# Extra clock-raising matmuls on the tensor engine, at the start and through the attention-value phase

A Trainium2 kernel in raw Bass, reviewed for correctness before it was run.

## The reference

~~~python
import numpy as np
import jax
import jax.numpy as jnp
def _softmax(x, axis=-1):
    return jax.nn.softmax(x, axis=axis)
def _gelu(x):
    return jax.nn.gelu(x, approximate=True)
def _silu(x):
    return jax.nn.silu(x)
def _sigmoid(x):
    return jax.nn.sigmoid(x)
def _layernorm(x, axis=-1, eps=1e-05):
    m = jnp.mean(x, axis=axis, keepdims=True)
    v = jnp.var(x, axis=axis, keepdims=True)
    return (x - m) / jnp.sqrt(v + eps)
def _scatter_add(tgt, idx, src, axis=0):
    return tgt.at[idx].add(src)
def _segment_sum(src, seg, n):
    return jax.ops.segment_sum(src, seg, n)
kernel_name = 'mk_vit_tower_cls_d1_tok_img1024_r4_c891e0'
def setup_inputs(seed: int=0):
    np.random.seed(seed)
    _w = jnp.asarray
    def _rec_inputs():
        import jax
        import jax.numpy as jnp
        _rk = jax.random.key(seed)
        x = -0.000348323 + 0.999952 * jax.random.normal(jax.random.fold_in(_rk, 1), (8, 3, 128, 128), jnp.float32)
        cls_tok = 0.02 * jax.random.normal(jax.random.fold_in(_rk, 5), (1, 1, 256), jnp.float32)
        return (x, cls_tok)
    x, cls_tok = _rec_inputs()
    def _L0_tok_setup():
        import jax, jax.numpy as jnp
        import numpy as np
        from jax import lax
        PATCH = 16
        key = jax.random.key(seed)
        k1, k2 = jax.random.split(key)
        B, C, IMG, HID = (32, 3, 96, 256)
        inputs = jax.random.normal(k1, (B, C, IMG, IMG), dtype=jnp.float32)
        flat = C * PATCH * PATCH
        W = jax.random.normal(k2, (flat, HID), dtype=jnp.float32) / np.sqrt(flat)
        return {'inputs': inputs, 'W': W}
    _L0_tok_all = _L0_tok_setup()
    _L0_tok_in = {k: v for k, v in _L0_tok_all.items() if k in ('W',)}
    del _L0_tok_all
    def _L0_attn_setup():
        import math
        import jax, jax.numpy as jnp
        import numpy as np
        B, S, D, H = (4, 256, 256, 16)
        HD = D // H
        EPS = 1e-05
        def _sinusoidal_encodings(length, d):
            pos = jnp.arange(length, dtype=jnp.float32)
            inv_freq = 1.0 / 10000.0 ** (jnp.arange(0.0, d, 2.0) / d)
            angles = pos[:, None] * inv_freq[None, :]
            enc = jnp.zeros((length, d), dtype=jnp.float32)
            enc = enc.at[:, 0::2].set(jnp.sin(angles))
            enc = enc.at[:, 1::2].set(jnp.cos(angles))
            return enc
        def _relative_shift(emb):
            b, h, l1, l2 = emb.shape
            padded = jnp.concatenate([jnp.zeros((b, h, l1, 1), emb.dtype), emb], axis=-1)
            padded = padded.reshape(b, h, l2 + 1, l1)
            return padded[:, :, 1:, :].reshape(b, h, l1, l2)
        key = jax.random.key(seed)
        ks = jax.random.split(key, 12)
        s = 0.02
        inp = {'x': jax.random.normal(ks[0], (B, S, D), dtype=jnp.float32), 'Wq': jax.random.normal(ks[1], (D, D), dtype=jnp.float32) * s, 'bq': jnp.zeros((D,), jnp.float32), 'Wk': jax.random.normal(ks[2], (D, D), dtype=jnp.float32) * s, 'bk': jnp.zeros((D,), jnp.float32), 'Wv': jax.random.normal(ks[3], (D, D), dtype=jnp.float32) * s, 'bv': jnp.zeros((D,), jnp.float32), 'Wpos': jax.random.normal(ks[4], (D, D), dtype=jnp.float32) * s, 'Wf': jax.random.normal(ks[5], (D, D), dtype=jnp.float32) * s, 'bf': jnp.zeros((D,), jnp.float32), 'u': jax.random.normal(ks[6], (H, HD), dtype=jnp.float32) * s, 'v': jax.random.normal(ks[7], (H, HD), dtype=jnp.float32) * s, 'gamma': jnp.ones((D,), jnp.float32), 'beta': jnp.zeros((D,), jnp.float32)}
        return inp
    _L0_attn_all = _L0_attn_setup()
    _L0_attn_in = {k: v for k, v in _L0_attn_all.items() if k in ('Wq', 'bq', 'Wk', 'bk', 'Wv', 'bv', 'Wpos', 'Wf', 'bf', 'u', 'v', 'gamma', 'beta')}
    del _L0_attn_all
    def _L0_ffn_setup():
        import jax, jax.numpy as jnp
        import numpy as np
        E, K, D = (8, 2, 256)
        B, S = (2, 1024)
        def _layernorm(x, g, b, eps=1e-06):
            m = jnp.mean(x, axis=-1, keepdims=True)
            v = jnp.var(x, axis=-1, keepdims=True)
            return (x - m) * jax.lax.rsqrt(v + eps) * g + b
        key = jax.random.key(seed)
        ks = jax.random.split(key, 6)
        n = lambda k, shape, scale: jax.random.normal(k, shape, jnp.float32) * scale
        return {'x': n(ks[0], (B, S, D), 1.0), 'gate_w': n(ks[1], (D, E), 0.02), 'w1': n(ks[2], (E, D, 2 * D), 0.02), 'b1': jnp.zeros((E, 2 * D), jnp.float32), 'w2': n(ks[3], (E, 2 * D, D), 0.02), 'b2': jnp.zeros((E, D), jnp.float32), 'ln_g': jnp.ones((E, D), jnp.float32), 'ln_b': jnp.zeros((E, D), jnp.float32)}
    _L0_ffn_all = _L0_ffn_setup()
    _L0_ffn_in = {k: v for k, v in _L0_ffn_all.items() if k in ('gate_w', 'w1', 'b1', 'w2', 'b2', 'ln_g', 'ln_b')}
    del _L0_ffn_all
    return {'x': x, 'cls_tok': cls_tok, 'L0_tok_W': _L0_tok_in['W'], 'L0_attn_Wq': _L0_attn_in['Wq'], 'L0_attn_bq': _L0_attn_in['bq'], 'L0_attn_Wk': _L0_attn_in['Wk'], 'L0_attn_bk': _L0_attn_in['bk'], 'L0_attn_Wv': _L0_attn_in['Wv'], 'L0_attn_bv': _L0_attn_in['bv'], 'L0_attn_Wpos': _L0_attn_in['Wpos'], 'L0_attn_Wf': _L0_attn_in['Wf'], 'L0_attn_bf': _L0_attn_in['bf'], 'L0_attn_u': _L0_attn_in['u'], 'L0_attn_v': _L0_attn_in['v'], 'L0_attn_gamma': _L0_attn_in['gamma'], 'L0_attn_beta': _L0_attn_in['beta'], 'L0_ffn_gate_w': _L0_ffn_in['gate_w'], 'L0_ffn_w1': _L0_ffn_in['w1'], 'L0_ffn_b1': _L0_ffn_in['b1'], 'L0_ffn_w2': _L0_ffn_in['w2'], 'L0_ffn_b2': _L0_ffn_in['b2'], 'L0_ffn_ln_g': _L0_ffn_in['ln_g'], 'L0_ffn_ln_b': _L0_ffn_in['ln_b']}
def reference(x, cls_tok, L0_tok_W, L0_attn_Wq, L0_attn_bq, L0_attn_Wk, L0_attn_bk, L0_attn_Wv, L0_attn_bv, L0_attn_Wpos, L0_attn_Wf, L0_attn_bf, L0_attn_u, L0_attn_v, L0_attn_gamma, L0_attn_beta, L0_ffn_gate_w, L0_ffn_w1, L0_ffn_b1, L0_ffn_w2, L0_ffn_b2, L0_ffn_ln_g, L0_ffn_ln_b):
    import jax
    import jax.numpy as jnp
    def _L0_tok_ref(inputs, W):
        import jax, jax.numpy as jnp
        import numpy as np
        from jax import lax
        PATCH = 16
        B, C, H, Wimg = inputs.shape
        patches = lax.conv_general_dilated_patches(inputs, filter_shape=[PATCH, PATCH], window_strides=[PATCH, PATCH], padding='VALID', dimension_numbers=('NCHW', 'HWIO', 'NCHW'))
        patches = patches.reshape(B, -1, C * PATCH * PATCH)
        return jnp.einsum('bnf,fh->bnh', patches, W)
    def _L0_attn_ref(x, Wq, bq, Wk, bk, Wv, bv, Wpos, Wf, bf, u, v, gamma, beta):
        import math
        import jax, jax.numpy as jnp
        import numpy as np
        B, S, D, H = (4, 256, 256, 16)
        HD = D // H
        EPS = 1e-05
        def _sinusoidal_encodings(length, d):
            pos = jnp.arange(length, dtype=jnp.float32)
            inv_freq = 1.0 / 10000.0 ** (jnp.arange(0.0, d, 2.0) / d)
            angles = pos[:, None] * inv_freq[None, :]
            enc = jnp.zeros((length, d), dtype=jnp.float32)
            enc = enc.at[:, 0::2].set(jnp.sin(angles))
            enc = enc.at[:, 1::2].set(jnp.cos(angles))
            return enc
        def _relative_shift(emb):
            b, h, l1, l2 = emb.shape
            padded = jnp.concatenate([jnp.zeros((b, h, l1, 1), emb.dtype), emb], axis=-1)
            padded = padded.reshape(b, h, l2 + 1, l1)
            return padded[:, :, 1:, :].reshape(b, h, l1, l2)
        b, s, d = x.shape
        mu = jnp.mean(x, axis=-1, keepdims=True)
        var = jnp.mean((x - mu) ** 2, axis=-1, keepdims=True)
        xn = (x - mu) * jax.lax.rsqrt(var + EPS) * gamma + beta
        pe = _sinusoidal_encodings(s, d)
        q = (xn @ Wq + bq).reshape(b, s, H, HD)
        k = (xn @ Wk + bk).reshape(b, s, H, HD)
        val = (xn @ Wv + bv).reshape(b, s, H, HD)
        p = (pe @ Wpos).reshape(s, H, HD)
        AC = jnp.einsum('bihd,bjhd->bhij', q + u, k)
        BD = jnp.einsum('bihd,jhd->bhij', q + v, p)
        BD = _relative_shift(BD)
        attn = jax.nn.softmax((AC + BD) / math.sqrt(d), axis=-1)
        out = jnp.einsum('bhij,bjhd->bihd', attn, val).reshape(b, s, d)
        out = out @ Wf + bf
        return out
    def _L0_ffn_ref(x, gate_w, w1, b1, w2, b2, ln_g, ln_b):
        import jax, jax.numpy as jnp
        import numpy as np
        E, K, D = (8, 2, 256)
        B, S = (2, 1024)
        def _layernorm(x, g, b, eps=1e-06):
            m = jnp.mean(x, axis=-1, keepdims=True)
            v = jnp.var(x, axis=-1, keepdims=True)
            return (x - m) * jax.lax.rsqrt(v + eps) * g + b
        orig_shape = x.shape
        xt = x.reshape(-1, orig_shape[-1])
        scores = xt @ gate_w
        ew, ei = jax.lax.top_k(scores, K)
        ew = jax.nn.softmax(ew, axis=-1)
        mask = ei[None, :, :] == jnp.arange(E)[:, None, None]
        wE = jnp.sum(ew[None, :, :] * mask, axis=-1)
        h = jax.nn.gelu(jnp.einsum('td,edf->etf', xt, w1) + b1[:, None, :], approximate=False)
        o = jnp.einsum('etf,efd->etd', h, w2) + b2[:, None, :]
        y = _layernorm(xt[None, :, :] + o, ln_g[:, None, :], ln_b[:, None, :])
        out = jnp.einsum('et,etd->td', wE, y)
        return out.reshape(orig_shape)
    h = _L0_tok_ref(x, L0_tok_W)
    h = jnp.concatenate([jnp.broadcast_to(cls_tok, (h.shape[0], 1, h.shape[2])), h], axis=1)
    h = h + _L0_attn_ref(_layernorm(h, axis=-1), L0_attn_Wq, L0_attn_bq, L0_attn_Wk, L0_attn_bk, L0_attn_Wv, L0_attn_bv, L0_attn_Wpos, L0_attn_Wf, L0_attn_bf, L0_attn_u, L0_attn_v, L0_attn_gamma, L0_attn_beta)
    h = h + _L0_ffn_ref(_layernorm(h, axis=-1), L0_ffn_gate_w, L0_ffn_w1, L0_ffn_b1, L0_ffn_w2, L0_ffn_b2, L0_ffn_ln_g, L0_ffn_ln_b)
    return h
_drawn_inputs = setup_inputs
def setup_inputs(seed=0):
    import zlib
    import numpy as np
    out = dict(_drawn_inputs(seed))
    spreads = {'L0_attn_bq': (0.0, 0.8),
     'L0_attn_bk': (0.0, 2.0),
     'L0_attn_bv': (0.0, 0.1),
     'L0_attn_bf': (0.0, 0.1),
     'L0_attn_gamma': (1.0, 0.6),
     'L0_attn_beta': (0.0, 0.532),
     'L0_ffn_b1': (0.0, 0.8),
     'L0_ffn_b2': (0.0, 0.1),
     'L0_ffn_ln_g': (1.0, 0.2),
     'L0_ffn_ln_b': (0.0, 0.1)}
    factors = {'cls_tok': 3.651,
     'L0_attn_Wq': 8.0,
     'L0_attn_Wk': 8.0,
     'L0_attn_Wpos': 8.0,
     'L0_attn_u': 45.07,
     'L0_attn_v': 64.0}
    for name, (base, spread) in spreads.items():
        noise = np.random.default_rng([zlib.crc32(name.encode()), seed]).standard_normal(out[name].shape)
        drawn = base * np.exp(spread * noise) if base else spread * noise
        out[name] = jnp.asarray(drawn.astype(out[name].dtype))
    for name, factor in factors.items():
        out[name] = (out[name] * factor).astype(out[name].dtype)
    return out
~~~

## The kernel before

This version passed the check below.

Parts that the change does not touch are left out, as marked.

~~~python
from contextlib import ExitStack
import concourse.bass as bass
from concourse import mybir
F32 = mybir.dt.float32
F32R = mybir.dt.float32r
U32 = mybir.dt.uint32
ALU = mybir.AluOpType
ACT = mybir.ActivationFunctionType
AX = mybir.AxisListType.X
P = 128
B = 8
NP = 64
S = NP + 1
D = 256
DC = D // P
H = 16
HD = D // H
QH = 4
NQ = H // QH
T = B * NP // P
FP = 3 * 16 * 16
KP = FP // P
E = 8
F = 2 * D
FC = F // P
HALF = B + T // 2 * P
NT = 2 * HALF
EPS = 1e-5
EPS_FFN = 1e-6
QC = QH * S
# ... lines 31 to 66 left out
PARAMS = ["bq", "bk", "bv", "u", "v", "gamma", "beta"]
def build(nc, consts, params, xp, cls_tok, tok_w, wq, wk, wv, wpos, wf, bf, gate_w, w1, b1t, w2, b2,
          ln_g, ln_b, out, at):
    with ExitStack() as ctx:
        def sb(name, shape, dt=F32):
            return ctx.enter_context(nc.sbuf_tensor(name, shape, dt))
        def sem(name):
            return ctx.enter_context(nc.semaphore(name))
        C = sb("C", [P, consts.shape[1]])
# ... lines 76 to 78 left out
        PAR = sb("PAR", [P, len(PARAMS) * DC])
# ... lines 80 to 174 left out
        with nc.sbuf_tensor("arena", [P, kq_n + pt_n + 2 * (em_n + 2 * sc_n + H * NP)], F32) as arena:
# ... lines 176 to 188 left out
        HIGH = T * P + B
# ... lines 190 to 193 left out
        psum = ctx.enter_context(nc.psum_tensor("psum", [P, 8, 512], F32))
        scratch = nc.dram_tensor("shift_scratch", [T * P * (S + 1) * H], F32, kind="Internal")
# ... lines 196 to 797 left out
                norm2_scale(n)
            norm2(T - 1)
            norm2(T)
            norm2_scale(T - 1)
            norm2_scale(T)
            for n in range(T - 2, T + 1):
                tx_low(n)
            def hsplit(e, p, m):
                dve.wait_ge(sems["gelu"], 2 * (FC * e + m + 1))
                if not isinstance(e, int) or e >= 2:
                    dve.wait_ge(sems["o_ps"], (T + 1) * (e - 1))
                nc.vector.tensor_tensor(hid_lh[:, p, m, T * P:HIGH], hid[:, m, 0:B],
                                        hid_lh[:, p, m, HIGH:HIGH + B].bitcast(F32), ALU.subtract)\
                    .then_inc(sems["hsplit"], 1)
                nc.vector.tensor_tensor(hid_lh[:, p, m, 0:T * P].rearrange("p (a n) -> p a n", a=2),
                                        hid[:, m, :].rearrange("p (a n) -> p a n", a=2)[:, :, B:],
                                        hid_lh[:, p, m, HIGH:].bitcast(F32)
                                        .rearrange("p (a n) -> p a n", a=2)[:, :, B:], ALU.subtract)\
                    .then_inc(sems["hsplit"], 1)
            dve.wait_ge(sems["gate_ps"], 1)
            nc.vector.tensor_copy(gate[:, 0:T, :], psum[:, 7, 0:T * E].rearrange("p (t n) -> p t n", t=T))\
                .then_inc(sems["gate_sb"], 1)
            nc.vector.tensor_copy(gate[0:B, T, :], psum[0:B, 7, T * E:(T + 1) * E]).then_inc(sems["gate_sb"], 1)
            dve.wait_ge(sems["gate_sb"], 2)
            for n in range(T + 1):
                nc.vector.max(top[:, n, :], gate[:, n, :]).then_inc(sems["tops"], 1)
            dve.wait_ge(sems["tops"], T + 1)
            for n in range(T + 1):
                nc.vector.max_index(top_at[:, n, :], top[:, n, :], gate[:, n, :]).then_inc(sems["tops"], 1)
            nc.vector.tensor_tensor(tw[:, :, 0], top[:, :, 1], top[:, :, 0], ALU.subtract).then_inc(sems["diff"], 1)
            dve.wait_ge(sems["tops"], 2 * (T + 1))
            link(nc.vector.tensor_copy(top_atf[:, :, :], top_at[:, :, 0:2]))
            for k in range(2):
                link(nc.vector.tensor_tensor(pick[:, k, :, :], const("iota").unsqueeze(1).to_broadcast([P, T + 1, E]),
                                             top_atf[:, :, k:k + 1].to_broadcast([P, T + 1, E]), ALU.is_equal))
            hsplit(0, 0, 0)
            dve.wait_ge(sems["dexp"], 1)
            link(nc.vector.tensor_scalar(tw[:, :, 2], tw[:, :, 1], 1.0, None, ALU.add))
            link(nc.vector.reciprocal(tw[:, :, 3], tw[:, :, 2]))
            link(nc.vector.tensor_tensor(tw[:, :, 2], tw[:, :, 3], tw[:, :, 1], ALU.mult))
            for k in range(2):
                link(nc.vector.tensor_tensor(pick[:, k, :, :], pick[:, k, :, :],
                                             tw[:, :, 3 - k:4 - k].to_broadcast([P, T + 1, E]), ALU.mult))
            nc.vector.tensor_tensor(wE[:, :, :], pick[:, 0, :, :], pick[:, 1, :, :], ALU.add).then_inc(sems["wE"], 1)
            dve.wait_ge(sems["wE"], 1)
            nc.vector.tensor_scalar(wE_d[:, :, :], wE[:, :, :], float(D) ** 0.5, None, ALU.mult).then_inc(sems["wE"], 1)
            def residual(e, p, t):
                last = isinstance(e, int) and e == E - 1
                dve.wait_ge(sems["o_ps"], (T + 1) * e + t + (2 if last else 1))
                if t == 0:
                    dve.wait_ge(sems["xb"], e + 1)
                nc.vector.scalar_tensor_tensor(res[:, p, t, :], psum[:, 4 + t % 2, 0:D], 1.0, xb[:, p, t, :],
                                               ALU.mult, ALU.add, accum_out=res_sum[:, p, t:t + 1])\
                    .then_inc(sems["r"], 1)
                dve.wait_ge(sems["r"], T * e + t + 1)
                nc.vector.tensor_scalar(neg_mean[:, p, t:t + 1], res_sum[:, p, t:t + 1], -1.0 / D, None, ALU.mult)\
                    .then_inc(sems["negm"], 1)
            def add_expert(e, p, t, n=None):
                if n is None:
                    n = T * e + t
                if t == 0:
                    dve.wait_ge(sems["escale"], 3 * e + 3)
                if not isinstance(n, int) or n >= 1:
                    dve.wait_ge(sems["p2"], n)
                nc.vector.scalar_tensor_tensor(scaled[:, :], res[:, p, t, :], neg_mean[:, p, t:t + 1],
                                               g_rows[:, bass.ds(e, 1), :].rearrange("p o d -> p (o d)"),
                                               ALU.add, ALU.mult).then_inc(sems["scaled"], 1)
                dve.wait_ge(sems["scaled"], n + 1)
                nc.vector.scalar_tensor_tensor(acc[:, t, :], scaled[:, :], e_scale[:, p, t:t + 1], acc[:, t, :],
                                               ALU.mult, ALU.add).then_inc(sems["p2"], 1)
            for m in range(1, FC):
                if m == FC - 1:
                    dve.wait_ge(sems["wET_ps"], 1)
                    nc.vector.tensor_copy(wET[:, :, :], psum[0:E, 7, 0:T * P].rearrange("p (t n) -> p t n", t=T))\
                        .then_inc(sems["wET"], 1)
                hsplit(0, 0, m)
            def start_acc(t):
                dve.wait_ge(sems["lnb_ps"], t + 1)
                nc.vector.tensor_tensor(acc[:, t, :], psum[:, 6 + t % 2, 0:D], h_tok[:, t, :], ALU.add)\
                    .then_inc(sems["acc0"], 1)
            def class_rows():
                dve.wait_ge(sems["wcol_ps"], 1)
                nc.vector.tensor_tensor_reduce(wcol_x[:, :], psum[0:E * B, 7, D:D + E], const("expert", E * B), 1.0, 0.0,
                                               ALU.mult, ALU.add, wcol[:, :]).then_inc(sems["wsel"], 1)
                dve.wait_ge(sems["wsel"], 1)
                nc.vector.tensor_scalar(wsel[:, :], const("imageof", E * B), wcol[:, :], None, ALU.mult)\
                    .then_inc(sems["wsel"], 1)
                dve.wait_ge(s_clsrows, 16 * 3)
                nc.vector.tensor_tensor(x_cls[:, :], psum[0:E * B, 7, 0:D], b2_cls[:, :], ALU.add)\
                    .then_inc(sems["x_cls"], 1)
            def slot(e, p, k):
                for m in range(FC):
                    hsplit(e + 1, 1 - p, m)
                    if isinstance(e, int) and e == 0 and m < 2:
                        start_acc(2 * m)
                        start_acc(2 * m + 1)
                    residual(e, p, m)
                    if not isinstance(e, int) or e >= 1:
                        add_expert(e - 1, 1 - p, m)
                    if isinstance(e, int) and e == 0 and m == 2:
                        class_rows()
            slot(0, 0, 0)
            dve.wait_ge(s_g, 16)
            with dve.Fori(0, 2) as i:
                slot(2 * i + 1, 1, i)
                slot(2 * i + 2, 0, i + 1)
            for e in range(5, E - 1):
                slot(e, e % 2, e // 2)
            e, p = E - 1, (E - 1) % 2
            for t in range(T):
                if t < 2:
                    add_expert(e - 1, 1 - p, t)
                residual(e, p, t)
            for t in range(2):
                add_expert(e, p, t, T * (E - 2) + 2 + t)
            dve.wait_ge(sems["o_cls"], 16 * 2 * E)
            dve.wait_ge(sems["x_cls"], 1)
            link(nc.vector.tensor_tensor(r_cls[:, :], o_cls[:, 0, :], o_cls[:, 1, :], ALU.add))
            link(nc.vector.tensor_tensor(r_cls[:, :], r_cls[:, :], x_cls[:, :], ALU.add))
            link(nc.vector.bn_stats(stats[0:E * B, T, :], r_cls[:, :]))
            link(nc.vector.bn_aggr(mv[0:E * B, T, :], stats[0:E * B, T, :]))
            nc.vector.tensor_scalar(cls_small[:, 3:4], mv[0:E * B, T, 1:2], EPS_FFN, None, ALU.add)\
                .then_inc(sems["cls_var"], 1)
            link(nc.vector.scalar_tensor_tensor(r_cls[:, :], r_cls[:, :], mv[0:E * B, T, 0:1], g_cls[:, :],
                                                ALU.subtract, ALU.mult))
            dve.wait_ge(sems["last_acc"], 1)
            dve.wait_ge(sems["escale"], 3 * e + 6)
            add_expert(e, p, 2, T * (E - 2) + 4)
            dve.wait_ge(sems["cls_rs"], 1)
            nc.vector.scalar_tensor_tensor(r_cls[:, :], r_cls[:, :], cls_small[:, 4:5], lnb_cls[:, :],
                                           ALU.mult, ALU.add).then_inc(sems["y_cls"], 1)
            dve.wait_ge(sems["clsout_ps"], 1)
            nc.vector.tensor_tensor(acc_cls[:, :], psum[0:B, 7, 0:D], h_cls[:, :], ALU.add).then_inc(sems["clsout"], 1)
        @block.tensor
        def _(pe):
            mm = nc.tensor.matmul
            def raise_clock(n, bank, c0=0):
                for _ in range(n):
                    mm(psum[:, bank, c0:c0 + P], ones[:, :], ones[:, :], start=True, stop=True)
            pe.wait_ge(sems["ones"], 1)
            raise_clock(8, 7)
            def embed(t):
                pe.wait_ge(s_xp[t], 16)
                if t == T - 1:
                    pe.wait_ge(sems["p_quad"], DC)
                for k in range(KP):
                    if t == 0 and k % (KP // 2) == 0:
                        pe.wait_ge(s_wtok[k // (KP // 2)], 16)
                    last = mm(psum[:, t, 0:D], xp_sb[:, t, k * P:(k + 1) * P], w_tok[:, k, :],
                              start=(k == 0), stop=(k == KP - 1))
                last.then_inc(sems["hps"], 1)
            def turn_xn(t):
                p = t % 2
                pe.wait_ge(sems["xn"], t + 2)
                if t == 1:
                    pe.wait_ge(sems["xnT"], DC)
                if t >= 2:
                    pe.wait_ge(sems["k_ev"], 2 * (t - 1))
                for k in range(DC):
                    last = nc.tensor.transpose(psum[:, 4 + p, k * P:(k + 1) * P], xn[:, t, k * P:(k + 1) * P], ident)
                last.then_inc(sems["tz"], 1)
            def content(t):
                pe.wait_ge(sems["k_quad"], 4 * (t + 1))
                if t + 1 < T:
                    pe.wait_ge(sems["emb_a"], 2 * (t + 2))
                    pe.wait_ge(sems["emb_v"], 2 * (t + 2))
                else:
                    pe.wait_ge(sems["added"], t)
                for q in range(NQ):
                    rows = slice((q % 2) * NP, (q % 2 + 1) * NP)
                    for i in range(2):
                        last = mm(psum[i * NP:(i + 1) * NP, q, 0:QC],
                                  quT[rows, q // 2, t * P + i * NP:t * P + (i + 1) * NP],
                                  k_quad[rows, 2 * t + i, q // 2, :, :].rearrange("p h s -> p (h s)"),
                                  start=True, stop=True)
                last.then_inc(sems["ac_ps"], 1)
            def qkv(t):
                p = t % 2
                pe.wait_ge(sems["xnT"], DC * (t + 2))
                if t == 0:
                    pe.wait_ge(sems["q0_ev"], 2 * DC)
                    pe.wait_ge(sems["k0_ev"], DC)
                else:
                    pe.wait_ge(sems["q_ev"], 4 * t)
                for g in range(DC):
                    for k in range(DC):
                        last = mm(psum[:, 6, g * P:(g + 1) * P], w_q[:, k, g * P:(g + 1) * P], xnT[:, p, k, :, 0, :],
                                  start=(k == 0), stop=(k == DC - 1))
                last.then_inc(sems["qps"], 1)
                if t >= 2:
                    content(t - 2)
                for g in range(DC):
                    for k in range(DC):
                        last = mm(psum[:, 4 + p, (2 + g) * P:(3 + g) * P], w_k[:, k, g * P:(g + 1) * P],
                                  xnT[:, p, k, :, 0, :], start=(k == 0), stop=(k == DC - 1))
                last.then_inc(sems["kps"], 1)
                if t + 1 < T:
                    turn_xn(t + 1)
                if t == 0:
                    pe.wait_ge(sems["v0_ev"], 1)
                else:
                    pe.wait_ge(sems["v_ev"], t)
                for i in range(2):
                    for k in range(DC):
                        both = xnT[:, p, k, i, :, :].rearrange("p a s -> p (a s)")
                        last = mm(psum[:, 7, i * D:(i + 1) * D], both, w_v[:, k, :], start=(k == 0), stop=(k == DC - 1))
                last.then_inc(sems["vps"], 1)
            def positions(t):
                pe.wait_ge(sems["q_ev"], 4 * (t + 1))
                if t >= 2:
                    pe.wait_ge(sems["added"], t - 1)
                for q in range(NQ):
                    if t == 0:
                        pe.wait_ge(sems["hsb"], T)
                    elif q < 2:
                        pe.wait_ge(sems["emb_a"], 2 * (t - 1) + q + 1)
                    else:
                        pe.wait_ge(sems["emb_v"], 2 * (t - 1) + q - 1)
                    rows = slice((q % 2) * NP, (q % 2 + 1) * NP)
                    mm(psum[:, q, 0:QC], qvT[rows, q // 2, t * P:(t + 1) * P],
                       p_quad[rows, q // 2, :, :].rearrange("p h s -> p (h s)"), start=True, stop=True)\
                        .then_inc(sems["emb_ps"], 1)
            embed(0)
            embed(1)
            pe.wait_ge(s_const, 16)
            pe.wait_ge(s_wp, 16)
            pe_T = const("pe")
            for g in range(DC):
                for k in range(DC):
                    last = mm(psum[:, T - 1, D + g * S:D + (g + 1) * S], w_p[:, k, g * P:(g + 1) * P],
                              pe_T[:, k * S:(k + 1) * S], start=(k == 0), stop=(k == DC - 1))
            last.then_inc(sems["pos_ps"], 1)
            pe.wait_ge(sems["xn"], 1)
            for k in range(DC):
                last = nc.tensor.transpose(psum[:, 5, k * B:(k + 1) * B], xn_cls[:, k * P:(k + 1) * P],
                                           ident[0:B, 0:B])
            last.then_inc(sems["tz"], 1)
            embed(2)
            turn_xn(0)
            pe.wait_ge(s_wqk, 32)
            pe.wait_ge(sems["xnT"], DC)
            for c, w in enumerate((w_q, w_k)):
                for g in range(DC):
                    for k in range(DC):
                        last = mm(psum[:, 6, (c * DC + g) * B:(c * DC + g + 1) * B], w[:, k, g * P:(g + 1) * P],
                                  xnT_cls[:, k, :], start=(k == 0), stop=(k == DC - 1))
            last.then_inc(sems["cls_qk"], 1)
            pe.wait_ge(s_wv, 16)
            for k in range(DC):
                last = mm(psum[0:H, 7, 0:D], xnT_cls[:, k, 0:1].to_broadcast([P, H]), w_v[:, k, :],
                          start=(k == 0), stop=(k == DC - 1))
            last.then_inc(sems["cls_v"], 1)
            embed(3)
            def class_content():
                pe.wait_ge(sems["z_spread"], 2 * DC)
                pe.wait_ge(sems["k_ev"], 2 * T)
                pe.wait_ge(sems["q_ev"], 4 * T)
                pe.wait_ge(sems["v_ev"], T)
                for half in range(2):
                    for g in range(DC):
                        mm(psum[:, 6 + half, 0:4 * S], z_cls[:, g, :, :].rearrange("p b h -> p (b h)"),
                           kT[:, g, 4 * half:4 * half + 4, :].rearrange("p b s -> p (b s)"),
                           start=(g == 0), stop=(g == DC - 1))
            def class_positions():
                pe.wait_ge(sems["z_spread"], 3 * DC)
                for g in range(DC):
                    mm(psum[:, 7, 4 * S:4 * S + 1], z_last[:, g, :, :].rearrange("p b h -> p (b h)"), pT[:, g, S - 1:S],
                       start=(g == 0), stop=(g == DC - 1))
                for g in range(DC):
                    last = mm(psum[:, 7, 4 * S + 2:5 * S], z_next[:, g, :, :].rearrange("p b h -> p (b h)"),
                              pT[:, g, 0:S - 2], start=(g == 0), stop=(g == DC - 1))
                last.then_inc(sems["clsac_ps"], 1)
            def turn_classes():
                pe.wait_ge(sems["cls_norm"], 1)
                nc.tensor.transpose(psum[:, 7, 0:P], p_cls[:, :, :].rearrange("p a s -> p (a s)"), ident)
                pe.wait_ge(sems["e0"], 1)
                mm(psum[0:H, 7, P:P + B], const("headof"), e_cls0[:, :], start=True, stop=True)\
                    .then_inc(sems["tcls_ps"], 1)
            def turn(t):
                p = t % 2
                pe.wait_ge(sems["normed"], 2 * (t + 1))
                if t == 0:
                    pe.wait_ge(sems["k_ev"], 2 * T)
                for half in range(2):
                    if t >= 1:
                        pe.wait_ge(sems["te_ev"], 4 * t)
                    for n in range(4):
                        pair = 4 * half + n
                        last = nc.tensor.transpose(psum[:, 4 + half, n * P:(n + 1) * P],
                                                   prob[:, p, 2 * pair:2 * pair + 2, :].rearrange("p h j -> p (h j)"), ident)
                    last.then_inc(sems["te_ps"], 1)
            def turn_0(t):
                p = t % 2
                if t == 0:
                    pe.wait_ge(sems["tcls_ev"], 3)
                else:
                    pe.wait_ge(sems["pv_ev"], 4 * t)
                nc.tensor.transpose(psum[0:H, 7, 3 * P:4 * P], prob0[:, p, :], ident).then_inc(sems["te0_ps"], 1)
            def values(t):
                pe.wait_ge(sems["te_ev"], 4 * (t + 1))
                pe.wait_ge(sems["te0_ev"], t + 1)
                for g in range(DC):
                    for i in range(2):
                        b = 2 * t + i
                        c0 = (2 * g + i) * S
                        mm(psum[:, 7, c0:c0 + S], v0_row[:, g * P:(g + 1) * P], probT_cls[:, b, :],
                           start=True, stop=False, skip_group_check=True)
                        for c in range(4):
                            pair = 4 * g + c
                            last = mm(psum[32 * c:32 * c + 32, 7, c0:c0 + S], v_pair[:, b, 32 * pair:32 * pair + 32],
                                      probT[:, b, pair, :], start=False, stop=(c == 3), skip_group_check=True)
                last.then_inc(sems["pv_ps"], 1)
            def project(t):
                if t == 0:
                    pe.wait_ge(s_wf, 16)
                elif t < T:
                    pe.wait_ge(sems["h2"], t)
                else:
                    pe.wait_ge(sems["added"], T)
                pe.wait_ge(sems["pv_ev"], 4 * t + 2 if t < T else 4 * T)
                rows, bank = (P, 6) if t < T else (B, 0)
                for k in range(DC):
                    x = outT[:, k, 2 * t:2 * t + 2, :].rearrange("p i s -> p (i s)") if t < T else outT_cls[:, k, :]
                    last = mm(psum[0:rows, bank, 0:D], x, w_f[:, k, :], start=(k == 0), stop=(k == DC - 1))
                last.then_inc(sems["wf_ps"], 1)
            def turn_x(n):
                rows = P if n < T else B
                if n >= 2:
                    pe.wait_ge(sems["tx_l"], n - 1)
                x = xn[:, n, :] if n < T else xn_cls[:, :]
                pe.wait_ge(sems["xt"], n + 1)
                pe.wait_ge(sems["te_ev"], 4 * T)
                for k in range(DC):
                    last = nc.tensor.transpose(psum[:, 4 + n % 2, k * rows:(k + 1) * rows], x[:, k * P:(k + 1) * P],
                                               ident[0:rows, 0:rows])
                last.then_inc(sems["tx_ps"], 1)
            def gate_scores(half):
                if half == 1:
                    pe.wait_ge(sems["tx_l"], 2)
                    pe.wait_ge(sems["pad"], 2)
                    pe.wait_ge(sems["gw_split"], 2)
                    pe.wait_ge(sems["pv_ev"], 4 * T)
                else:
                    pe.wait_ge(sems["tx_l"], T + 1)
                    pe.wait_ge(sems["h2"], T)
                for k in range(DC):
                    for w, x in ((w_gate_h, xT_h), (w_gate_h, xT_l), (w_gate_l, xT_h)):
                        last = mm(psum[0:E, 6 + half, 0:HALF], w[:, k, :], x[:, k, half * HALF:(half + 1) * HALF],
                                  start=(k == 0 and w is w_gate_h and x is xT_h), stop=(k == DC - 1 and w is w_gate_l))
                last.then_inc(sems["gateT_ps"], 1)
            def hidden(e, p, m, halves=(0, 1)):
                ahead = 1 in halves and len(halves) == 1
                if m == 0:
                    pe.wait_ge(sems["w1h"], e + 1)
                    pe.wait_ge(sems["w1l"], e + 1)
                if isinstance(e, int) and e == 0 and m < 2:
                    if ahead:
                        pe.wait_ge(sems["added"], T)
                        pe.wait_ge(sems["tx_l"], 2)
                    else:
                        pe.wait_ge(sems["tx_l"], T + 1)
                        pe.wait_ge(sems["h2"], T + 1)
                else:
                    pe.wait_ge(sems["gelu"], 2 * (FC * e + m - 1))
                for k in range(DC):
                    cols = slice(k * F + m * P, k * F + (m + 1) * P)
                    for w, x in ((w1_h, xT_h), (w1_h, xT_l), (w1_l, xT_h)):
                        for half in halves:
                            last = mm(psum[:, 2 * (m % 2) + half, 0:HALF], w[:, p, cols],
                                      x[:, k, half * HALF:(half + 1) * HALF],
                                      start=(k == 0 and w is w1_h and x is xT_h), stop=(k == DC - 1 and w is w1_l))
                if not ahead:
                    last.then_inc(sems["hid_ps"], 1)
            def output(e, p, t):
                if t == 0:
                    pe.wait_ge(sems["hsplit"], 2 * FC * (e + 1))
                    pe.wait_ge(sems["w2h"], e + 1)
                    pe.wait_ge(sems["w2l"], e + 1)
                if isinstance(e, int) and e == 0 and t < 2:
                    if t == 0:
                        pe.wait_ge(sems["te_ev"], 4 * T)
                else:
                    pe.wait_ge(sems["r"], T * e + t - 1)
                for m in range(FC):
                    cols = slice(m * D, (m + 1) * D)
                    for low, w in ((False, w2_h), (False, w2_l), (True, w2_h)):
                        c0 = (t + 2) % T * P if low else HIGH + column(t)
                        last = mm(psum[:, 4 + t % 2, 0:D], hid_lh[:, p, m, c0:c0 + P], w[:, p, cols],
                                  start=(m == 0 and not low and w is w2_h), stop=(m == FC - 1 and low))
                last.then_inc(sems["o_ps"], 1)
            def output_cls(e, p):
                bank = 7 if isinstance(e, int) and e == E - 1 else 6
                if isinstance(e, int) and e == 0:
                    pe.wait_ge(sems["acc0"], T)
                elif bank == 7:
                    pe.wait_ge(sems["x_cls"], 1)
                else:
                    pe.wait_ge(sems["cls_row"], e)
                if isinstance(e, int) and e == E - 1:
                    pe.wait_ge(sems["hsplit"], 2 * FC * (e + 1))
                    pe.wait_ge(sems["w2h"], e + 1)
                    pe.wait_ge(sems["w2l"], e + 1)
                for m in range(FC):
                    cols = slice(m * D, (m + 1) * D)
                    mm(psum[0:2 * B, bank, 0:D], hid_lh[:, p, m, T * P:HIGH + B], w2_h[:, p, cols],
                       start=(m == 0), stop=(m == FC - 1), skip_group_check=True)
                    last = mm(psum[0:B, bank, 0:D], hid_lh[:, p, m, HIGH:HIGH + B], w2_l[:, p, cols],
                              start=False, stop=(m == FC - 1), skip_group_check=True)
                last.then_inc(sems["o_ps"], 1)
            for t in range(T):
                qkv(t)
                positions(t)
            turn(0)
            class_content()
            class_positions()
            content(T - 2)
            turn(1)
            turn_classes()
            for t in range(T):
                if 1 <= t < T - 1:
                    turn(t + 1)
                if t == T - 1:
                    turn_x(t - 2)
                turn_0(t)
                if t == 0:
                    content(T - 1)
                else:
                    project(t - 1)
                if t == T - 2:
                    turn_x(t - 2)
                values(t)
            hidden(0, 0, 0, (1,))
            project(T - 1)
            project(T)
            turn_x(T - 2)
            gate_scores(1)
            turn_x(T - 1)
            hidden(0, 0, 1, (1,))
            turn_x(T)
            gate_scores(0)
            hidden(0, 0, 0, (0,))
            pe.wait_ge(sems["gateT"], 3)
            for n in range(T):
                nc.tensor.transpose(psum[:, 7, n * E:(n + 1) * E], gateT[:, n * P:(n + 1) * P], ident[0:E, 0:E])
            nc.tensor.transpose(psum[0:B, 7, T * E:(T + 1) * E], gateT_cls[:, :], ident[0:E, 0:E])\
                .then_inc(sems["gate_ps"], 1)
            for m in range(1, FC):
                hidden(0, 0, m, (0,) if m < 2 else (0, 1))
            pe.wait_ge(sems["wE"], 1)
            for t in range(T):
                last = nc.tensor.transpose(psum[0:E, 7, t * P:(t + 1) * P], wE[:, t, :], ident)
            last.then_inc(sems["wET_ps"], 1)
            def norm_bias(t):
                if t == 0:
                    pe.wait_ge(sems["wET"], 1)
                    pe.wait_ge(s_lnb, 16)
                if t >= 2:
                    pe.wait_ge(sems["acc0"], t - 1)
                mm(psum[:, 6 + t % 2, 0:D], wET[:, t, :], lnb_rows[:, :], start=True, stop=True)\
                    .then_inc(sems["lnb_ps"], 1)
            def cls_rows_of():
                pe.wait_ge(sems["acc0"], T)
                mm(psum[0:E * B, 7, D:D + E], const("spread", B), wE[0:B, T, :], start=True, stop=True)
                mm(psum[0:E * B, 7, 0:D], const("spread", B), xn_cls[:, :], start=True, stop=True)\
                    .then_inc(sems["wcol_ps"], 1)
            def slot(e, p, k):
                for m in range(FC):
                    hidden(e + 1, 1 - p, m)
                    if isinstance(e, int) and e == 0 and m < 2:
                        norm_bias(2 * m)
                        norm_bias(2 * m + 1)
                    output(e, p, m)
                    if isinstance(e, int) and e == 0 and m == 2:
                        cls_rows_of()
                output_cls(e, p)
            slot(0, 0, 0)
            with pe.Fori(0, 2) as i:
                slot(2 * i + 1, 1, i)
                slot(2 * i + 2, 0, i + 1)
            for e in range(5, E - 1):
                slot(e, e % 2, e // 2)
            output_cls(E - 1, (E - 1) % 2)
            for t in range(T):
                output(E - 1, (E - 1) % 2, t)
            pe.wait_ge(sems["y_cls"], 1)
            pe.wait_ge(sems["wsel"], 2)
            mm(psum[0:B, 7, 0:D], wsel[:, :], r_cls[:, :], start=True, stop=True).then_inc(sems["clsout_ps"], 1)
def kernel(x, cls_tok, L0_tok_W, L0_attn_Wq, L0_attn_bq, L0_attn_Wk, L0_attn_bk, L0_attn_Wv, L0_attn_bv,
           L0_attn_Wpos, L0_attn_Wf, L0_attn_bf, L0_attn_u, L0_attn_v, L0_attn_gamma, L0_attn_beta,
           L0_ffn_gate_w, L0_ffn_w1, L0_ffn_b1, L0_ffn_w2, L0_ffn_b2, L0_ffn_ln_g, L0_ffn_ln_b):
    import numpy as np
    import concourse.bacc as bacc
    from concourse.bass_utils import run_bass_kernel_spmd
    at, table = constants()
    patches = np.asarray(x).reshape(B, 3, 8, 16, 8, 16).transpose(0, 1, 3, 5, 2, 4).reshape(T, P, KP, P)
    patches = np.ascontiguousarray(patches.transpose(0, 3, 2, 1)).reshape(T, P, KP * P)
    vectors = [L0_attn_bq, L0_attn_bk, L0_attn_bv, L0_attn_u, L0_attn_v, L0_attn_gamma, L0_attn_beta]
    params = np.concatenate([np.asarray(a).reshape(DC, P).T for a in vectors], 1)
    b1t = np.asarray(L0_ffn_b1).reshape(E, FC, P).transpose(2, 0, 1)
    arrays = {
        "consts": table, "params": params, "patches": patches, "cls_tok": cls_tok, "tok_w": L0_tok_W,
        "wq": L0_attn_Wq, "wk": L0_attn_Wk, "wv": L0_attn_Wv, "wpos": L0_attn_Wpos, "wf": L0_attn_Wf,
        "bf": L0_attn_bf, "gate_w": L0_ffn_gate_w, "w1": L0_ffn_w1, "b1t": b1t, "w2": L0_ffn_w2,
        "b2": L0_ffn_b2, "ln_g": L0_ffn_ln_g, "ln_b": L0_ffn_ln_b,
    }
    arrays = {f"in_{k}": np.ascontiguousarray(a) for k, a in arrays.items()}
    nc = bacc.Bacc("TRN2", target_bir_lowering=False, num_devices=1, dynamic_dma_scratch_size=1024)
    args = [nc.dram_tensor(k, a.shape, mybir.dt.from_np(a.dtype), kind="ExternalInput").ap()
            for k, a in arrays.items()]
    out = nc.dram_tensor("out", (B, S, D), F32, kind="ExternalOutput").ap()
    build(nc, *args, out, at)
    r = run_bass_kernel_spmd(nc, [arrays], core_ids=[0])
    return r.results[0]["out"]
~~~

## The change

The change keeps the tensor engine's clock raised through stretches where the engine would otherwise wait for softmax and evacuation work. It lengthens the opening run of dummy 128-column matmuls from 8 to 10. It adds 5 more after the class rows are turned, 6 after `values(0)` and 12 after `values(1)`. The new runs write into bank 6, and those inside the loop use columns from `D` upwards so that the projection result in columns 0 to `D` keeps its data.

~~~diff
--- before.py
+++ after.py
@@ -934,9 +934,9 @@
             def raise_clock(n, bank, c0=0):
                 for _ in range(n):
                     mm(psum[:, bank, c0:c0 + P], ones[:, :], ones[:, :], start=True, stop=True)
             pe.wait_ge(sems["ones"], 1)
-            raise_clock(8, 7)
+            raise_clock(10, 7)
             def embed(t):
                 pe.wait_ge(s_xp[t], 16)
                 if t == T - 1:
                     pe.wait_ge(sems["p_quad"], DC)
@@ -1212,8 +1212,9 @@
             class_positions()
             content(T - 2)
             turn(1)
             turn_classes()
+            raise_clock(5, 6)
             for t in range(T):
                 if 1 <= t < T - 1:
                     turn(t + 1)
                 if t == T - 1:
@@ -1225,8 +1226,10 @@
                     project(t - 1)
                 if t == T - 2:
                     turn_x(t - 2)
                 values(t)
+                if t < 2:
+                    raise_clock((6, 12)[t], 6, D)
             hidden(0, 0, 0, (1,))
             project(T - 1)
             project(T)
             turn_x(T - 2)
~~~

## The check

The check is the build for the chip, then a run in the instruction-level simulator with its race detector on. The run must end, and the outputs must be finite and agree with the reference within bounds. The ways it can end:

A. it passes
B. a data race: two accesses to the same memory (SBUF, PSUM or DRAM) that nothing orders, a PSUM bank conflict among them
C. a semaphore race: a wait that different increments can meet, or an increment or clear that is not ordered with a wait and can change what the wait sees
D. deadlock or hang: instructions wait on each other for ever, whether the build finds the cycle, the simulator stops, or the run times out
E. NaN or inf turns up in an output or on the way
F. wrong values: finite, but they differ from the reference by more than the check allows
G. a read of memory that was never written or still holds another tile's data, or an access out of bounds
H. the build refuses the kernel: no space, an operand or instruction that the hardware rules do not allow, or a check of the builder such as low-precision accumulation
I. the chip stops the program with an error

## The review, before the run

Constants: T = 4, DC = 2, S = 65, D = 256, P = 128. A `raise_clock` call is a run of `start=True, stop=True` matmuls over all 128 partitions. It has no wait and no increment of its own, so only the waits already passed by the tensor engine protect it.

**Semaphores.** No `then_inc` and no `wait_ge` is added, so every count is unchanged. No new wait can block, and no new semaphore race or deadlock can arise.

**Opening run, 8 to 10, bank 7.** It follows `pe.wait_ge(sems["ones"], 1)`. Bank 7 has no earlier reader, and its next writer is the class value matmul on the same engine. Safe.

**`raise_clock(5, 6)` after `turn_classes()`.** It writes bank 6, columns 0:128. The last data there are the class logits from `class_content` (half 0, columns 0:260). `turn_classes` has just waited for `cls_norm` and `e0`, which come after the class softmax has used those logits. The softmax code is among the omitted lines, but the ordering is very likely transitive. The next real write to the bank is `project(0)`, on the same engine.

**`raise_clock(6, 6, D)` after `values(0)`.** It writes bank 6, columns 256:384. `project(0)` comes only in trip t = 1, so no projection result is outstanding. Safe on the same grounds.

**`raise_clock(12, 6, D)` after `values(1)`.** In trip t = 1 the tensor engine issues these in order:
- `turn(2)`, with `normed >= 6` and `te_ev >= 8`
- `turn_0(1)`, with `pv_ev >= 4`
- `project(0)`, which writes `psum[0:128, 6, 0:256]` and increments `wf_ps`
- `values(1)`, with `te_ev >= 8` and `te0_ev >= 2`
- the twelve dummy matmuls into `psum[:, 6, 256:384]`

Once `wf_ps` is 1, the consumer that increments `h2` may read bank 6, columns 0:256, on all partitions. The first code on the tensor engine that waits on `h2` for that read is `project(1)`, in trip t = 2, through `pe.wait_ge(sems["h2"], t)`. That comes after the dummy run.

Could another wait order the read earlier? `te_ev >= 8` was already met in `turn(2)`, before `project(0)` was issued, so it says nothing about a read that depends on `project(0)`. `te0_ev >= 2` reports the evacuation of `turn_0(1)`, which is issued before `project(0)`. It would cover the read only if the evacuating engine had itself performed the `h2` add, or had waited for it directly or through other engines, before that evacuation. This is an unlikely order, and it would make the `h2 >= 1` wait in `project(1)` redundant. So a tensor write and a read by another engine in bank 6, same quadrants, are unordered.

The bytes are disjoint (0:256 against 256:384), and that appears to be why `c0 = D` is used. The Trainium skill's page "PSUM — Partial Sum Buffer" says a different address in the same bank and quadrant still collides, and that guards must go by bank and quadrant.

The rest of the kernel follows that rule. `embed(T - 1)` waits for `p_quad` although it writes columns 0:256 and the position result sits at 256:386. `turn_0(t)` waits `pv_ev >= 4 * t` although it writes columns 384:512 and `values` uses 0:260. The new run has no such guard.

**Numerics and written bits.** `start=True` clears the bank's bits, not its data. The projection group is already closed with `stop=(k == DC - 1)`, and `project(1)` opens with `start=True`. No live column is overwritten, so no wrong value is expected from the data themselves.

**Shapes and bounds.** Columns 256:384 lie inside the 512-column bank. `(6, 12)[t]` is indexed only for t < 2. `ones` is already used by the opening run. The build should accept all of this.

**Least trusted place:** the twelve dummy matmuls after `values(1)`, against the read of `project(0)` in bank 6. The remaining doubts are whether the detector judges PSUM by bank, and the omitted order of the `h2` and `te0_ev` instructions.

Chances: A 0.24, B 0.69, C 0.01, D 0.01, E 0.01, F 0.01, G 0.01, H 0.01, I 0.01.

Forecast: B

## The result

The version failed with a data race.

~~~text
PsumBankConflict: PSUM bank conflict (core 0): PE WRITE(psum) and the earlier DVE READ(psum) both use PSUM bank 6, partitions 0-31, and nothing orders them: the earlier instruction is DVE instruction #96 and engine PE is only synchronized with DVE instructions through #86. Two engines may not access one 2048-byte PSUM bank within the same 32-partition quadrant at the same time, reads included and whether or not their bytes overlap (here partitions 0-127 on DVE and 0-127 on PE): the bank is one single-ported RAM per partition and the hardware does not arbitrate. On trn2 the NEFF runs to completion and NRT reports TRAINIUM_NC_ERROR_TYPE_PSUM_COLLISION (NRT_EXEC_COMPLETED_WITH_ERR, code 1004), a colliding read can return corrupted data and a colliding Activation or DVE write is mostly dropped; measured for every pairing of a PE write, an Activation read or write and a DVE read or write in one block, clean across quadrants and across banks. Order the two with a semaphore wait, or put them on different banks. (neuron-cc's scheduler fences such pairs, in a pass concourse does not run; Tile serializes the accesses to each PSUM bank.)
Prior Instruction I-1112 : DVE TensorTensor wait:S[s_hbf]>=2 out=[dt.float32@h_tok_set:[[1024, 128], [1, 256]]] in=[dt.float32@psum_set+3072:[[4096, 128], [1, 256]], dt.float32@h_tok_set:[[1024, 128], [1, 256]]] op=AluOpType.add  update:S[s_h2]++1
Current Instruction I-1970 :  PE Matmult out=[dt.float32@psum_set+3328:[[4096, 128], [1, 128]]] in=[dt.float32@ones_set:[[128, 128], [1, 128]], dt.float32@ones_set:[[128, 128], [1, 128]]] start_tensor_calc=True stop_tensor_calc=True tile_size=(128, 128) tile_position=(0, 0) 
~~~

## The repair

A later version passed the same check. Against the failing version:

~~~diff
--- before.py
+++ after.py
@@ -1221,20 +1221,23 @@
                     turn_x(t - 2)
                 turn_0(t)
                 if t == 0:
                     content(T - 1)
                 else:
                     project(t - 1)
                 if t == T - 2:
                     turn_x(t - 2)
                 values(t)
-                if t < 2:
-                    raise_clock((6, 12)[t], 6, D)
+                if t == 0:
+                    raise_clock(8, 6)
+                if t == 1:
+                    pe.wait_ge(sems["added"], T)
+                    raise_clock(10, 1)
             hidden(0, 0, 0, (1,))
             project(T - 1)
             project(T)
             turn_x(T - 2)
             gate_scores(1)
             turn_x(T - 1)
             hidden(0, 0, 1, (1,))
             turn_x(T)
             gate_scores(0)
~~~

## Why

The faulting write is the dummy run added at the end of the loop body:

`if t < 2:`
`raise_clock((6, 12)[t], 6, D)`

The message gives both parties by address. The PE output is at `psum_set+3328`. A bank holds 512 fp32 columns, so bank 6 starts at 6 × 512 = 3072, and 3328 is column 256 of bank 6, which is `D`. Both matmul inputs are `ones_set`, so this is a `raise_clock` matmul called with `c0 = D`. The other new run in bank 6, `raise_clock(5, 6)`, starts at column 0 and would show 3072.

The DVE instruction reads `psum_set+3072`, 256 columns wide, adds it into `h_tok` and increments `s_h2`. Those are the columns that `project` writes for t < T. The `h_tok` operand has no offset and a row pitch of 1024, which is T × D = 4 × 256, so the add belongs to token tile 0 and reads the result of `project(0)`.

That fixes the trip. `project(0)` is issued in trip t = 1, through `project(t - 1)`, so its reader cannot precede the dummy run of trip 0. Trips 2 and 3 have no dummy run. The conflict is therefore with the twelve matmuls after `values(1)`.

In code order the tensor engine in trip 1 issues `turn(2)`, `turn_0(1)`, `project(0)`, `values(1)` and then the dummy run. The first printed wait on `h2` that would cover the add is `pe.wait_ge(sems["h2"], t)` in `project(1)`, which comes in trip 2. The waits passed before the dummy run are, in trip 1, `normed >= 6`, `te_ev >= 8`, `pv_ev >= 4`, `s_wf >= 16`, `pv_ev >= 2` and `te0_ev >= 2`, and those of earlier code. According to the tool they order PE only with DVE instructions through #86, while the add is #96.

The columns are disjoint, 0:256 against 256:384. The tool states that this does not matter: both use bank 6, and both cover partitions 0-127.

The repair replaces the trip-1 run with `pe.wait_ge(sems["added"], T)` and `raise_clock(10, 1)`. Moving the run to bank 1 takes the write away from the `project(0)` read. Bank 1 was last used for scores: `content(T - 1)`, issued in trip 0, writes banks 0 to 3. The lines that increment `added` are left out, but the wait on it to T should cover the reads of those scores. It is one of the waits that `hidden(0, 0, 0, (1,))` makes after the loop, before writing bank 1 itself. This is a cure, since the two engines no longer share a bank there; it does not merely quiet the detector.

The trip-0 edit, from 6 matmuls at column `D` to `raise_clock(8, 6)`, has nothing to do with the fault. It stays in bank 6 without a new wait, and the version passes; no projection result exists yet in trip 0. The change from 12 to 10 matmuls is likewise unrelated. `raise_clock(10, 7)` and `raise_clock(5, 6)` remain in the passing version.

A smaller alternative would keep bank 6 and put `pe.wait_ge(sems["h2"], 1)` before the trip-1 run (not run). It would make the tensor engine wait for the add at that point, and the omitted vector-engine lines would have to be read first, to see that the add does not stand behind work that needs later tensor instructions.

The evidence does not settle which wait gives the #86 bound. It also does not show whether the `added` wait alone, with the run left in bank 6, would have ordered the add.

## On a chip

It would be expected to do harm on a chip when the two accesses overlap in time. The PSUM page records TensorE writes against VectorE reads in one bank and quadrant, disjoint columns included, as raising `PSUM_COLLISION` with status 1004 and mostly returning wrong data to the reader. No run here shows how often these two would overlap on hardware.

## The review in hindsight

The review named the fault, the two parties and the letter. The deciding step was: "The only code that waits for that read is `project(1)`, in trip t = 2, through `pe.wait_ge(sems["h2"], t)`. That comes after the dummy run." It then refused to let disjoint columns close the question and held the pair to bank and quadrant, which is the rule the tool's message states.

It also separated the new runs correctly. It called the run after `values(0)` safe because `project(0)` comes only in trip 1, and judged `raise_clock(5, 6)` very likely ordered. The repaired version keeps bank 6 in both places and passes.

The rejection of `te0_ev >= 2` as a possible ordering rested partly on likelihood, since the DVE lines are left out. The message's bound, #86 against #96, confirms it.

## What to carry to other kernels

When dummy or filler matmuls are added, treat each as a real PSUM write. Find the last access to its bank, read or write, by each other engine, and check which wait the tensor engine has already passed for it. Disjoint columns do not help, since the rule goes by bank and 32-partition quadrant. In an unrolled loop, repeat the search for each trip: here the same bank had no projection reader after `values(0)`, and one that nothing ordered after `values(1)`. A bank whose next real writer already waits for its readers is a candidate for filler, with that wait also put in front of the filler; check that the wait can be met at the earlier point and that nothing in the bank is still needed.
